# A change to a kernel

A Trainium2 kernel in Tile for eight cores. Each change is traced through the code before it is run; then its result is given, and at the end why.

## The inputs

From the reference program:

~~~python
kernel_name = 'mk_recurrent_d1_jaxref_r8_7c90e2'
~~~

The reference program's inputs, by name, type and shape, before any split over the cores:

~~~text
L0_attn_x: bfloat16 [4, 1024, 256]
L0_attn_q_w: bfloat16 [256, 256]
L0_attn_q_b: bfloat16 [256]
L0_attn_k_w: bfloat16 [256, 256]
L0_attn_k_b: bfloat16 [256]
L0_attn_v_w: bfloat16 [256, 256]
L0_attn_v_b: bfloat16 [256]
L0_attn_o_w: bfloat16 [256, 256]
L0_attn_o_b: bfloat16 [256]
L0_ffn_gate_w: bfloat16 [256, 8]
L0_ffn_fc1_w: bfloat16 [8, 256, 256]
L0_ffn_fc1_b: bfloat16 [8, 256]
L0_ffn_fc2_w: bfloat16 [8, 256, 256]
L0_ffn_fc2_b: bfloat16 [8, 256]
L0_ffn_alpha: bfloat16 [8]
~~~

## The kernel

This version passes the check below.

~~~python
from contextlib import ExitStack
import concourse.bass as bass
from concourse import mybir
F32 = mybir.dt.float32
BF16 = mybir.dt.bfloat16
U32 = mybir.dt.uint32
ACTF = mybir.ActivationFunctionType
ALU = mybir.AluOpType
ENG = mybir.EngineType
SHIFT = 38.0
EPS = 1e-5
def input_shard_spec():
    return {"L0_attn_x": (("core_a", "core_b"), None, None)}
def kernel(tc, ins, outs):
    nc = tc.nc
    out = outs[0]
    x = ins["L0_attn_x"]
    with ExitStack() as st:
        st.enter_context(nc.allow_low_precision(reason="bf16 operands, fp32 accumulation"))
        st.enter_context(nc.allow_non_contiguous_dma(reason="small bias loads"))
        sb = st.enter_context(tc.sbuf_pool(name="sb", bufs=1))
        wk = st.enter_context(tc.sbuf_pool(name="wk", bufs=2))
        pb = st.enter_context(tc.sbuf_pool(name="pb", bufs=3))
        big = st.enter_context(tc.psum_pool(name="big", bufs=3))
        sm = st.enter_context(tc.psum_pool(name="sm", bufs=1))
        dram = st.enter_context(tc.tile_pool(name="dr", bufs=1, space=bass.MemoryType.DRAM))
        xr = x[0].rearrange("(j p) d -> p j d", p=128)
        xa = sb.tile([128, 8, 256], BF16, name="xa")
        for t in range(4):
            js = slice(2 * t, 2 * t + 2)
            (nc.sync if t % 2 == 0 else nc.scalar).dma_start(out=xa[:, js, :], in_=xr[:, js, :])
        wnat = {}
        for i, n in enumerate(("q", "k", "v", "o")):
            wnat[n] = sb.tile([128, 2, 256], BF16, name=f"w{n}n")
        def load_w(eng, n):
            eng.dma_start(
                out=wnat[n][:],
                in_=ins[f"L0_attn_{n}_w"][:, :].rearrange("(c p) d -> p c d", p=128),
            )
        load_w(nc.sync, "q")
        load_w(nc.scalar, "k")
        qrow = sb.tile([1, 4, 4, 32], BF16, name="qrow")
        krow = sb.tile([1, 4, 4, 32], BF16, name="krow")
        kraw = sb.tile([1, 4, 4, 16], BF16, name="kraw")
        nc.vector.memset(qrow[:], 0.0)
        nc.vector.memset(krow[:], 0.0)
        nc.vector.memset(qrow[:, :, :, 0:1], 1.0)
        nc.vector.memset(krow[:, :, :, 17:18], 1.0)
        nc.gpsimd.dma_start(
            out=qrow[:, :, :, 1:17],
            in_=ins["L0_attn_q_b"][:].rearrange("(o t g d) -> o t g d", o=1, t=4, g=4),
        )
        nc.gpsimd.dma_start(
            out=kraw[:], in_=ins["L0_attn_k_b"][:].rearrange("(o t g d) -> o t g d", o=1, t=4, g=4)
        )
        load_w(nc.sync, "v")
        gwt = sb.tile([128, 2, 8], BF16, name="gwt")
        nc.scalar.dma_start(
            out=gwt[:], in_=ins["L0_ffn_gate_w"][:, :].rearrange("(c p) e -> p c e", p=128)
        )
        every = sb.tile([128, 4, 8, 256], BF16, name="every")
        cc = st.enter_context(
            tc.collective(replica_groups=[list(range(8))], shared_outs=[every[:]], sems=4)
        )
        pid = nc.partition_id()
        h = pid % 2
        xo = sb.tile([128, 4, 256], BF16, name="xo")
        xor = x[0].rearrange("(t p h) d -> h p t d", t=4, p=128, h=2)
        nc.scalar.dma_start(out=xo[:], in_=xor[bass.ds(h, 1)][0])
        f1 = sb.tile([128, 8, 2, 256], BF16, name="f1")
        f2 = sb.tile([128, 8, 2, 256], BF16, name="f2")
        for e in range(0, 8, 2):
            nc.sync.dma_start(
                out=f1[:, e : e + 2],
                in_=ins["L0_ffn_fc1_w"][e : e + 2].rearrange("e (c p) i -> p e c i", p=128),
            )
        fb1 = sb.tile([128, 8, 2], BF16, name="fb1")
        nc.sync.dma_start(
            out=fb1[:], in_=ins["L0_ffn_fc1_b"][:, :].rearrange("e (c p) -> p e c", p=128)
        )
        alp = sb.tile([128, 8], BF16, name="alp")
        nc.sync.dma_start(out=alp[:], in_=ins["L0_ffn_alpha"][:].partition_broadcast(128))
        vbb = sb.tile([128, 256], BF16, name="vbb")
        nc.scalar.dma_start(out=vbb[:], in_=ins["L0_attn_v_b"][:].partition_broadcast(128))
        load_w(nc.sync, "o")
        for e in range(0, 8, 4):
            nc.sync.dma_start(
                out=f2[:, e : e + 4],
                in_=ins["L0_ffn_fc2_w"][e : e + 4].rearrange("e (c p) i -> p e c i", p=128),
            )
        jlo = sb.tile([128, 128], F32, name="jlo")
        nc.gpsimd.iota(jlo[:, 0:64], [[2, 64]], base=0, channel_multiplier=0,
                       allow_small_or_imprecise_dtypes=True)
        nc.gpsimd.iota(jlo[:, 64:128], [[2, 64]], base=1, channel_multiplier=0,
                       allow_small_or_imprecise_dtypes=True)
        pidx = sb.tile([128, 1], F32, name="pidx")
        nc.gpsimd.iota(pidx[:], [[0, 1]], base=0, channel_multiplier=1,
                       allow_small_or_imprecise_dtypes=True)
        irow = sb.tile([1, 128], F32, name="irow")
        nc.gpsimd.iota(irow[:], [[2, 128]], base=0, channel_multiplier=0,
                       allow_small_or_imprecise_dtypes=True)
        idc = sb.tile([128, 128], F32, name="idc")
        nc.gpsimd.iota(idc[:], [[1, 128]], base=0, channel_multiplier=0,
                       allow_small_or_imprecise_dtypes=True)
        ident = sb.tile([128, 128], BF16, name="ident")
        nc.vector.tensor_scalar(out=ident[:], in0=idc[:], scalar1=pidx[:], scalar2=None,
                                op0=ALU.is_equal)
        hsrc = sb.tile([128, 2], F32, name="hsrc")
        nc.vector.memset(hsrc[:, 0:1], 0.0)
        nc.vector.memset(hsrc[:, 1:2], 1.0)
        hv = sb.tile([128, 1], F32, name="hv")
        nc.vector.tensor_copy(out=hv[:], in_=hsrc[:, bass.ds(h, 1)])
        nc.vector.tensor_scalar(out=jlo[:, 0:64], in0=jlo[:, 0:64], scalar1=hv[:], scalar2=None,
                                op0=ALU.add)
        nc.vector.tensor_scalar(out=jlo[:, 64:128], in0=jlo[:, 64:128], scalar1=hv[:],
                                scalar2=None, op0=ALU.subtract)
        perm = sb.tile([128, 128], BF16, name="perm")
        nc.vector.tensor_scalar(out=perm[:], in0=jlo[:], scalar1=pidx[:], scalar2=None,
                                op0=ALU.is_equal)
        one1 = sb.tile([1, 128], BF16, name="one1")
        nc.vector.memset(one1[:], 1.0)
        e17r = sb.tile([1, 4, 32], BF16, name="e17r")
        e0r = sb.tile([1, 4, 32], BF16, name="e0r")
        nc.vector.memset(e17r[:], 0.0)
        nc.vector.memset(e17r[:, :, 17:18], 1.0)
        nc.vector.memset(e0r[:], 0.0)
        nc.vector.memset(e0r[:, :, 0:1], -1.0)
        jrow16 = sb.tile([1, 128], BF16, name="jrow16")
        irow16 = sb.tile([1, 128], BF16, name="irow16")
        nc.vector.tensor_copy(out=jrow16[:], in_=jlo[0:1, :])
        nc.vector.tensor_scalar(out=irow16[:], in0=irow[:], scalar1=hv[0:1, :], scalar2=None,
                                op0=ALU.add)
        nc.vector.tensor_scalar(out=krow[:, :, :, 1:17], in0=kraw[:], scalar1=0.25, scalar2=None,
                                op0=ALU.mult)
        thr = sb.tile([128, 1], F32, name="thr")
        for g in range(4):
            nc.gpsimd.iota(thr[32 * g : 32 * g + 32, :], [[0, 1]], base=0, channel_multiplier=4,
                           allow_small_or_imprecise_dtypes=True)
        mhalf = sb.tile([128, 4], F32, name="mhalf")
        nc.vector.memset(mhalf[:], -0.5)
        mA = sb.tile([128, 2, 128], BF16, name="mA")
        mB = sb.tile([128, 2, 64], BF16, name="mB")
        def mask_consts():
            for b in range(2):
                thb = sb.tile([128, 1], F32, name=f"thb{b}")
                nc.vector.tensor_scalar(out=thb[:], in0=thr[:], scalar1=2.0 * b, scalar2=hv[:],
                                        op0=ALU.add, op1=ALU.add)
                nc.vector.tensor_scalar(out=mB[:, b, :], in0=jlo[:, 0:64], scalar1=thb[:],
                                        scalar2=None, op0=ALU.is_equal)
                nc.vector.tensor_scalar(out=mA[:, b, :], in0=jlo[:], scalar1=thb[:],
                                        scalar2=-1.0e30, op0=ALU.is_gt, op1=ALU.mult)
        par = sb.tile([128, 8], F32, name="par")
        nc.gpsimd.iota(par[:], [[1, 8]], base=0, channel_multiplier=0,
                       allow_small_or_imprecise_dtypes=True)
        wqT = sb.tile([128, 2, 16, 32], BF16, name="wqT")
        wkT = sb.tile([128, 2, 16, 32], BF16, name="wkT")
        nc.gpsimd.memset(wqT[:], 0.0)
        nc.gpsimd.memset(wkT[:], 0.0)
        VA = sb.tile([128, 8, 16, 17], BF16, name="VA")
        nc.gpsimd.memset(VA[:, :, :, 0:1], 1.0)
        ones = sb.tile([128, 128], BF16, name="ones")
        nc.gpsimd.memset(ones[:], 1.0)
        cmb = sb.tile([128, 4, 32], BF16, name="cmb")
        nc.gpsimd.memset(cmb[:], 0.0)
        cT = sb.tile([128, 4, 128], BF16, name="cT")
        nc.gpsimd.memset(cT[:], 0.0)
        fb2 = sb.tile([128, 256], BF16, name="fb2")
        nc.gpsimd.memset(fb2[:], 0.0)
        nc.gpsimd.dma_start(out=fb2[0:8, :], in_=ins["L0_ffn_fc2_b"][:, :])
        obr = sb.tile([128, 256], BF16, name="obr")
        nc.gpsimd.memset(obr[:], 0.0)
        nc.gpsimd.dma_start(out=obr[0:1, :], in_=ins["L0_attn_o_b"][:].partition_broadcast(1))
        PO = [sb.tile([128, 4, 4, 128], BF16, name=f"po{i}") for i in range(2)]
        for p_ in PO:
            nc.gpsimd.memset(p_[:], 0.0)
        st.enter_context(tc.manual_schedule(engines={ENG.PE, ENG.Activation}))
        CQ = sb.tile([128, 4, 128], F32, name="CQ")
        CK = sb.tile([128, 4, 128], F32, name="CK")
        def cq_ck():
            cp = big.tile([128, 2, 4, 128], F32, name="big", tag="big")
            for T in range(4):
                nc.tensor.matmul(out=cp[:, 0, T, :], lhsT=qrow[:, T].rearrange("o g d -> o (g d)"),
                                 rhs=one1[:], start=True, stop=False)
                nc.tensor.matmul(out=cp[:, 0, T, :], lhsT=e17r[:].rearrange("o g d -> o (g d)"),
                                 rhs=jrow16[:], start=False, stop=True)
                nc.tensor.matmul(out=cp[:, 1, T, :], lhsT=krow[:, T].rearrange("o g d -> o (g d)"),
                                 rhs=one1[:], start=True, stop=False)
                nc.tensor.matmul(out=cp[:, 1, T, :], lhsT=e0r[:].rearrange("o g d -> o (g d)"),
                                 rhs=irow16[:], start=False, stop=True)
            nc.scalar.activation(out=CQ[:], in_=cp[:, 0], func=ACTF.Copy)
            nc.scalar.activation(out=CK[:], in_=cp[:, 1], func=ACTF.Copy)
        wvT = sb.tile([128, 2, 256], BF16, name="wvT")
        woT = sb.tile([128, 2, 256], BF16, name="woT")
        def wtrans(n):
            ps = sm.tile([128, 2, 256], BF16, name="mm", tag="mm")
            for oc in range(2):
                for kc in range(2):
                    nc.tensor.transpose(
                        out=ps[:, kc, oc * 128 : (oc + 1) * 128],
                        in_=wnat[n][:, oc, kc * 128 : (kc + 1) * 128],
                        identity=ident[:],
                    )
            if n in "qk":
                nc.scalar.activation(
                    out=(wqT if n == "q" else wkT)[:, :, :, 1:17],
                    in_=ps[:].rearrange("p c (h d) -> p c h d", d=16),
                    func=ACTF.Copy, scale=1.0 if n == "q" else 0.25,
                )
            else:
                nc.scalar.activation(out=(wvT if n == "v" else woT)[:], in_=ps[:], func=ACTF.Copy)
        xn = sb.tile([128, 8, 256], BF16, name="xn")
        xnT = sb.tile([128, 2, 8, 128], BF16, name="xnT")
        QT = sb.tile([128, 4, 8, 128], BF16, name="QT")
        KT = sb.tile([128, 4, 4, 128], BF16, name="KT")
        def ln(t):
            st6 = wk.tile([128, 2, 6], F32, name="st6")
            mv = wk.tile([128, 2, 2], F32, name="mv")
            rs = wk.tile([128, 2], F32, name="rs")
            for i in range(2):
                nc.vector.bn_stats(out=st6[:, i, :], in_=xa[:, 2 * t + i, :])
                nc.vector.bn_aggr(out=mv[:, i, :], in_=st6[:, i, :])
            nc.vector.tensor_scalar(out=rs[:], in0=mv[:, :, 1], scalar1=EPS, scalar2=None,
                                    op0=ALU.add)
            nc.gpsimd.tensor_tensor(out=rs[:], in0=rs[:], in1=mhalf[:, 0:2], op=ALU.pow)
            for i in range(2):
                nc.vector.tensor_scalar(
                    out=xn[:, 2 * t + i, :], in0=xa[:, 2 * t + i, :], scalar1=mv[:, i, 0:1],
                    scalar2=rs[:, i : i + 1], op0=ALU.subtract, op1=ALU.mult,
                )
        def trans(t):
            ps = big.tile([128, 2, 2, 128], F32, name="big", tag="big")
            for kc in range(2):
                for i in range(2):
                    nc.tensor.matmul(
                        out=ps[:, kc, i, :], lhsT=xn[:, 2 * t + i, kc * 128 : (kc + 1) * 128],
                        rhs=perm[:], start=True, stop=True,
                    )
            nc.scalar.activation(out=xnT[:, :, 2 * t : 2 * t + 2, :], in_=ps[:], func=ACTF.Copy)
        def qkv(t):
            qp = big.tile([128, 4, 256], F32, name="big", tag="big")
            for T in range(4):
                for kc in range(2):
                    nc.tensor.matmul(
                        out=qp[:, T, :], lhsT=wqT[:, kc, 4 * T : 4 * T + 4, :],
                        rhs=xnT[:, kc, 2 * t : 2 * t + 2, :], start=kc == 0, stop=kc == 1,
                    )
            nc.vector.tensor_tensor(
                out=QT[:, :, 2 * t : 2 * t + 2, :],
                in0=qp[:].rearrange("p t (j c) -> p t j c", j=2),
                in1=CQ[:].unsqueeze(2).to_broadcast([128, 4, 2, 128]), op=ALU.add,
            )
            kv = big.tile([128, 2, 512], F32, name="big", tag="big")
            kp = kv[:, 0].rearrange("p (t c) -> p t c", t=4)
            for T in range(4):
                for kc in range(2):
                    nc.tensor.matmul(
                        out=kp[:, T, :], lhsT=wkT[:, kc, 4 * T : 4 * T + 4, :],
                        rhs=xnT[:, kc, 2 * t : 2 * t + 2, 0:64], start=kc == 0, stop=kc == 1,
                    )
            vp = kv[:, 1].rearrange("p (j c) -> p j c", j=2)
            for i in range(2):
                for kc in range(2):
                    nc.tensor.matmul(
                        out=vp[:, i, :], lhsT=xnT[:, kc, 2 * t + i, :], rhs=wvT[:, kc, :],
                        start=kc == 0, stop=kc == 1,
                    )
            nc.vector.tensor_tensor(out=KT[:, :, t, :], in0=kp, in1=CK[:], op=ALU.add)
            nc.vector.tensor_tensor(
                out=VA[:, 2 * t : 2 * t + 2, :, 1:17],
                in0=vp.rearrange("p j (h d) -> p j h d", d=16),
                in1=vbb[:].rearrange("p (h d) -> p h d", d=16).unsqueeze(1).to_broadcast(
                    [128, 2, 16, 16]),
                op=ALU.add,
            )
        xoT = sb.tile([128, 2, 512], BF16, name="xoT")
        G = sb.tile([128, 8, 512], BF16, name="G")
        fb1f = sb.tile([128, 8, 2], F32, name="fb1f")
        def router_pe():
            ps = big.tile([128, 2, 512], F32, name="big", tag="big")
            for kc in range(2):
                for J in range(8):
                    nc.tensor.matmul(
                        out=ps[:, kc, 64 * J : 64 * J + 64],
                        lhsT=xa[:, J, kc * 128 : (kc + 1) * 128], rhs=perm[:, 0:64],
                        start=True, stop=True)
            nc.scalar.activation(out=xoT[:], in_=ps[:], func=ACTF.Copy)
            lgp = sm.tile([128, 5, 8], F32, name="mm", tag="mm")
            for t in range(4):
                for kc in range(2):
                    nc.tensor.matmul(out=lgp[:, t, :], lhsT=xoT[:, kc, 128 * t : 128 * t + 128],
                                     rhs=gwt[:, kc, :], start=kc == 0, stop=kc == 1)
            for kc in range(2):
                nc.tensor.matmul(out=lgp[:, 4, :], lhsT=ones[:], rhs=gwt[:, kc, :],
                                 start=kc == 0, stop=kc == 1)
            return lgp
        def router_dve(lgp):
            nc.vector.tensor_copy(out=fb1f[:], in_=fb1[:])
            st2 = sb.tile([128, 4, 6], F32, name="st2")
            mv2 = sb.tile([128, 4, 2], F32, name="mv2")
            rs2 = sb.tile([128, 4], F32, name="rs2")
            for t in range(4):
                nc.vector.bn_stats(out=st2[:, t, :], in_=xo[:, t, :])
                nc.vector.bn_aggr(out=mv2[:, t, :], in_=st2[:, t, :])
            nc.vector.tensor_scalar(out=rs2[:], in0=mv2[:, :, 1], scalar1=EPS, scalar2=None,
                                    op0=ALU.add)
            nc.gpsimd.tensor_tensor(out=rs2[:], in0=rs2[:], in1=mhalf[:], op=ALU.pow)
            gs = sb.tile([128, 8], F32, name="gs")
            nc.vector.tensor_copy(out=gs[:], in_=lgp[:, 4, :])
            lg = sb.tile([128, 4, 8], F32, name="lg")
            nmg = sb.tile([128, 4, 8], F32, name="nmg")
            bc = [128, 4, 8]
            nc.vector.tensor_tensor(out=nmg[:], in0=gs[:].unsqueeze(1).to_broadcast(bc),
                                    in1=mv2[:, :, 0:1].to_broadcast(bc), op=ALU.mult)
            nc.vector.tensor_tensor(out=lg[:], in0=lgp[:, 0:4, :], in1=nmg[:], op=ALU.subtract)
            nc.vector.tensor_tensor(out=lg[:], in0=lg[:],
                                    in1=rs2[:].unsqueeze(2).to_broadcast(bc), op=ALU.mult)
            mx = sb.tile([128, 4, 8], F32, name="mx")
            mi = sb.tile([128, 4, 8], U32, name="mi")
            for t in range(4):
                nc.vector.max(out=mx[:, t, :], in_=lg[:, t, :])
                nc.vector.max_index(out=mi[:, t, :], in_max=mx[:, t, :], in_values=lg[:, t, :])
            mif = sb.tile([128, 4, 2], F32, name="mif")
            nc.vector.tensor_copy(out=mif[:], in_=mi[:, :, 0:2])
            dl = sb.tile([128, 4], F32, name="dl")
            ex = sb.tile([128, 4], F32, name="ex")
            w12 = sb.tile([128, 4, 2], F32, name="w12")
            nc.vector.tensor_tensor(out=dl[:], in0=mx[:, :, 1], in1=mx[:, :, 0], op=ALU.subtract)
            nc.scalar.activation(out=ex[:], in_=dl[:], func=ACTF.Exp)
            nc.vector.tensor_scalar(out=dl[:], in0=ex[:], scalar1=1.0, scalar2=None, op0=ALU.add)
            nc.vector.reciprocal(out=w12[:, :, 0], in_=dl[:])
            nc.vector.tensor_tensor(out=w12[:, :, 1], in0=ex[:], in1=w12[:, :, 0], op=ALU.mult)
            oh = sb.tile([128, 4, 2, 8], F32, name="oh")
            bc4 = [128, 4, 2, 8]
            nc.vector.tensor_tensor(
                out=oh[:], in0=par[:].unsqueeze(1).unsqueeze(1).to_broadcast(bc4),
                in1=mif[:].unsqueeze(3).to_broadcast(bc4), op=ALU.is_equal)
            nc.vector.tensor_tensor(out=oh[:], in0=oh[:],
                                    in1=w12[:].unsqueeze(3).to_broadcast(bc4), op=ALU.mult)
            nc.vector.tensor_tensor(out=lg[:], in0=oh[:, :, 0, :], in1=oh[:, :, 1, :], op=ALU.add)
            nc.vector.tensor_tensor(out=cmb[:, :, 0:8], in0=lg[:],
                                    in1=alp[:].unsqueeze(1).to_broadcast(bc), op=ALU.mult)
        def router_out():
            cps = sm.tile([32, 4, 128], BF16, name="mm", tag="mm")
            for t in range(4):
                nc.tensor.transpose(out=cps[:, t, :], in_=cmb[:, t, :], identity=ident[:])
            nc.vector.tensor_copy(out=cT[0:32], in_=cps[:])
            cd = dram.tile([8, 512], BF16, name="cd")
            nc.sync.dma_start(out=cd[:], in_=cT[0:8].rearrange("p t c -> p (t c)"))
            for e in range(0, 8, 4):
                nc.sync.dma_start(out=G[:, e : e + 4], in_=cd[e : e + 4, :].partition_broadcast(128))
        hT = sb.tile([128, 8, 2, 512], BF16, name="hT")
        def ffn1(e):
            hp = big.tile([128, 2, 512], F32, name="big", tag="big")
            for ic in range(2):
                for kc in range(2):
                    nc.tensor.matmul(
                        out=hp[:, ic, :], lhsT=f1[:, e, kc, ic * 128 : (ic + 1) * 128],
                        rhs=xnT[:, kc, :, 0:64], start=kc == 0, stop=kc == 1,
                    )
            for ic in range(2):
                nc.scalar.activation(out=hT[:, e, ic, :], in_=hp[:, ic, :], func=ACTF.Gelu,
                                     bias=fb1f[:, e, ic : ic + 1])
            nc.vector.tensor_tensor(
                out=hT[:, e], in0=hT[:, e], in1=G[:, e].unsqueeze(1).to_broadcast([128, 2, 512]),
                op=ALU.mult)
        gt = sb.tile([128, 4, 256], F32, name="gt")
        def ffn2(t):
            box = {}
            def first():
                box["fp"] = sm.tile([128, 256], F32, name="mm", tag="mm")
                nc.tensor.matmul(out=box["fp"][:], lhsT=cT[:, t, :], rhs=fb2[:], start=True,
                                 stop=False)
            def mid(e, ic):
                nc.tensor.matmul(
                    out=box["fp"][:], lhsT=hT[:, e, ic, 128 * t : 128 * t + 128],
                    rhs=f2[:, e, ic, :], start=False, stop=e == 7 and ic == 1)
            def last():
                th = wk.tile([128, 256], F32, name="th")
                nc.scalar.activation(out=th[:], in_=box["fp"][:], func=ACTF.Tanh, scale=0.5)
                nc.vector.scalar_tensor_tensor(out=gt[:, t, :], in0=th[:], scalar=1.0,
                                               in1=box["fp"][:], op0=ALU.add, op1=ALU.mult)
            l = [first]
            for e in range(8):
                for ic in range(2):
                    l.append(lambda e=e, ic=ic: mid(e, ic))
            l.append(last)
            return l
        oaccs = {}
        Ps = {}
        aTs = {}
        def qk_exp(t, J):
            imm = float(128 * J - 256 * t) - SHIFT
            odd = J == 2 * t + 1
            w = 64 if odd else 128
            lo = 128 - w
            P = PO[t % 2] if odd else pb.tile([128, 4, 4, 128], BF16, name="P")
            Ps[t, J] = P
            for gp in range(2):
                s = big.tile([128, 2, 512], F32, name="big", tag="big")
                for T in range(4):
                    for g2 in range(2):
                        g = 2 * gp + g2
                        nc.tensor.matmul(
                            out=s[:, g2, T * w : T * w + w],
                            lhsT=QT[32 * g : 32 * g + 32, T, J, :],
                            rhs=KT[32 * g : 32 * g + 32, T, t, lo:128],
                            start=T == 0, stop=T == 3 and J < 2 * t,
                            tile_position=(32 * g, 0), skip_group_check=True,
                        )
                if J >= 2 * t:
                    for b in range(2):
                        for g2 in range(2):
                            g = 2 * gp + g2
                            nc.tensor.matmul(
                                out=s[:, g2, 0 : 4 * w].rearrange(
                                    "p (t c) -> p t c", t=4)[:, :, 0:64],
                                lhsT=mA[32 * g : 32 * g + 32, b, :],
                                rhs=mB[32 * g : 32 * g + 32, b, :].unsqueeze(1).to_broadcast(
                                    [32, 4, 64]),
                                start=False, stop=b == 1,
                                tile_position=(32 * g, 0), skip_group_check=True,
                            )
                nc.scalar.activation(
                    out=P[:, 2 * gp : 2 * gp + 2, :, lo:128],
                    in_=s[:, :, 0 : 4 * w].rearrange("p g (t c) -> p g t c", t=4),
                    func=ACTF.Exp, bias=imm)
        def pv(t, J):
            if J == 0:
                oaccs[t] = sm.tile([128, 16, 17], F32, name="oacc", tag="oacc")
            P = Ps.pop((t, J))
            for T in range(4):
                for g in range(4):
                    hd = 4 * T + g
                    nc.tensor.matmul(
                        out=oaccs[t][:, hd, :], lhsT=P[:, g, T, :], rhs=VA[:, J, hd, :],
                        start=J == 0 and hd == 0, stop=J == 2 * t + 1, skip_group_check=True)
        def norm(t):
            oacc = oaccs[t]
            rc = wk.tile([128, 16, 1], F32, name="rc")
            nc.vector.reciprocal(out=rc[:], in_=oacc[:, :, 0:1])
            at = wk.tile([128, 16, 16], BF16, name="at")
            nc.vector.tensor_tensor(out=at[:], in0=oacc[:, :, 1:17],
                                    in1=rc[:].to_broadcast([128, 16, 16]), op=ALU.mult)
            return at
        def trans_o(t, at):
            aps = sm.tile([128, 2, 128], BF16, name="mm", tag="mm")
            atf = at[:].rearrange("p h d -> p (h d)")
            for kc in range(2):
                nc.tensor.transpose(out=aps[:, kc, :], in_=atf[:, kc * 128 : (kc + 1) * 128],
                                    identity=ident[:])
            aTs[t] = sb.tile([128, 2, 128], BF16, name=f"aT{t}")
            nc.vector.tensor_copy(out=aTs[t][:], in_=aps[:])
        def final(t):
            sp = sm.tile([128, 256], F32, name="mm", tag="mm")
            nc.tensor.matmul(out=sp[:], lhsT=onr[:], rhs=obr[:], start=True, stop=False)
            for kc in range(2):
                nc.tensor.matmul(out=sp[:], lhsT=aTs[t][:, kc, :], rhs=woT[:, kc, :], start=False,
                                 stop=kc == 1)
            v = wk.tile([128, 256], F32, name="v")
            nc.vector.scalar_tensor_tensor(out=v[:], in0=gt[:, t, :], scalar=0.5, in1=sp[:],
                                           op0=ALU.mult, op1=ALU.mult)
            ot = sb.tile([128, 256], BF16, name=f"ot{t}")
            nc.vector.tensor_tensor(out=ot[:], in0=v[:], in1=xo[:, t, :], op=ALU.add)
            n = cc.remote_dma_broadcast_einops(every[:, t], ot[:], remote_sem=cc.sems[t],
                                               repeat="R p f -> S p R f")
            cc.wait_inc(cc.sems[t], n, acquire=[every[:, t]])
            orr = out[:, :, :].rearrange("b (t p h) d -> t p b (h d)", t=4, p=128, h=2)
            nc.sync.dma_start(out=orr[t], in_=every[:, t].rearrange("p (b h) d -> p b (h d)", h=2))
        onr = ones
        ln(0)
        wtrans("q")
        trans(0)
        wtrans("k")
        ln(1)
        cq_ck()
        wtrans("v")
        trans(1)
        qkv(0)
        ln(2)
        mask_consts()
        qk_exp(0, 0)
        ln(3)
        trans(2)
        trans(3)
        qk_exp(0, 1)
        pv(0, 0)
        lgp = router_pe()
        router_dve(lgp)
        qkv(1)
        pv(0, 1)
        at = norm(0)
        router_out()
        qk_exp(1, 0)
        trans_o(0, at)
        qkv(2)
        qk_exp(1, 1)
        pv(1, 0)
        wtrans("o")
        qk_exp(1, 2)
        pv(1, 1)
        qkv(3)
        qk_exp(1, 3)
        pv(1, 2)
        ffn1(0)
        pv(1, 3)
        at = norm(1)
        for e in range(1, 8):
            ffn1(e)
            if e == 1:
                trans_o(1, at)
        units = [(2, J) for J in range(6)] + [(3, J) for J in range(8)]
        fill = ffn2(0)
        fill.append(lambda: final(0))
        fill += ffn2(1)
        fill.append(lambda: final(1))
        fill += ffn2(2)
        fill3 = ffn2(3)
        prev = None
        box = {}
        for k, (t, J) in enumerate(units):
            qk_exp(t, J)
            if prev is not None:
                pv(*prev)
                if prev == (2, 5):
                    box["at"] = norm(2)
            take = 7 if k < 2 else 9
            if k == 8:
                while fill:
                    fill.pop(0)()
                trans_o(2, box["at"])
            elif k == 9:
                final(2)
                fill = fill3
            for _ in range(min(take if t < 3 else 5, len(fill))):
                fill.pop(0)()
            prev = (t, J)
        pv(*prev)
        at = norm(3)
        while fill:
            fill.pop(0)()
        trans_o(3, at)
        final(3)
~~~

## The check

Each version is built for the chip and then run in the instruction-level simulator with its race detector on. The run must end, and the outputs must be finite and agree with the reference within bounds. A version can fail by a data race, a semaphore race, a deadlock, NaN or inf, wrong values, a read of memory that it has not written, or a refusal by the build. The simulator fills memory that was never written with NaN and refuses most reads of bytes that still belong to an earlier tile. Tile gives a tile its slot at its first write; tiles of one tag take their slots in the order in which the code first writes them, while other ready work may be reordered; a deadlock over slots is found when the kernel is built.

## Change 1, to the kernel above

~~~diff
--- before.py
+++ after.py
@@ -24,6 +24,8 @@
         big = st.enter_context(tc.psum_pool(name="big", bufs=3))
         sm = st.enter_context(tc.psum_pool(name="sm", bufs=1))
         dram = st.enter_context(tc.tile_pool(name="dr", bufs=1, space=bass.MemoryType.DRAM))
+        st.enter_context(tc.manual_schedule(
+            engines={ENG.PE, ENG.Activation, ENG.DVE, ENG.Pool}))
         xr = x[0].rearrange("(j p) d -> p j d", p=128)
         xa = sb.tile([128, 8, 256], BF16, name="xa")
         for t in range(4):
@@ -88,58 +90,67 @@
                 out=f2[:, e : e + 4],
                 in_=ins["L0_ffn_fc2_w"][e : e + 4].rearrange("e (c p) i -> p e c i", p=128),
             )
+        def iota(ap, pat, base=0, cm=0):
+            nc.gpsimd.iota(ap, pat, base=base, channel_multiplier=cm,
+                           allow_small_or_imprecise_dtypes=True)
+        pidx = sb.tile([128, 1], F32, name="pidx")
+        idc = sb.tile([128, 128], F32, name="idc")
         jlo = sb.tile([128, 128], F32, name="jlo")
-        nc.gpsimd.iota(jlo[:, 0:64], [[2, 64]], base=0, channel_multiplier=0,
-                       allow_small_or_imprecise_dtypes=True)
-        nc.gpsimd.iota(jlo[:, 64:128], [[2, 64]], base=1, channel_multiplier=0,
-                       allow_small_or_imprecise_dtypes=True)
-        pidx = sb.tile([128, 1], F32, name="pidx")
-        nc.gpsimd.iota(pidx[:], [[0, 1]], base=0, channel_multiplier=1,
-                       allow_small_or_imprecise_dtypes=True)
         irow = sb.tile([1, 128], F32, name="irow")
-        nc.gpsimd.iota(irow[:], [[2, 128]], base=0, channel_multiplier=0,
-                       allow_small_or_imprecise_dtypes=True)
-        idc = sb.tile([128, 128], F32, name="idc")
-        nc.gpsimd.iota(idc[:], [[1, 128]], base=0, channel_multiplier=0,
-                       allow_small_or_imprecise_dtypes=True)
+        thr = sb.tile([128, 1], F32, name="thr")
+        par = sb.tile([128, 8], F32, name="par")
+        mhalf = sb.tile([128, 4], F32, name="mhalf")
+        hsrc = sb.tile([128, 2], F32, name="hsrc")
+        wqT = sb.tile([128, 2, 16, 32], BF16, name="wqT")
+        wkT = sb.tile([128, 2, 16, 32], BF16, name="wkT")
+        VA = sb.tile([128, 8, 16, 17], BF16, name="VA")
+        ones = sb.tile([128, 128], BF16, name="ones")
+        cmb = sb.tile([128, 4, 32], BF16, name="cmb")
+        cT = sb.tile([128, 4, 128], BF16, name="cT")
+        fb2 = sb.tile([128, 256], BF16, name="fb2")
+        obr = sb.tile([128, 256], BF16, name="obr")
+        PO = [sb.tile([128, 4, 4, 128], BF16, name=f"po{i}") for i in range(2)]
+        one1 = sb.tile([1, 128], BF16, name="one1")
+        e17r = sb.tile([1, 4, 32], BF16, name="e17r")
+        e0r = sb.tile([1, 4, 32], BF16, name="e0r")
         ident = sb.tile([128, 128], BF16, name="ident")
+        hv = sb.tile([128, 1], F32, name="hv")
+        perm = sb.tile([128, 128], BF16, name="perm")
+        jrow16 = sb.tile([1, 128], BF16, name="jrow16")
+        irow16 = sb.tile([1, 128], BF16, name="irow16")
+        mA = sb.tile([128, 2, 128], BF16, name="mA")
+        mB = sb.tile([128, 2, 64], BF16, name="mB")
+        iota(pidx[:], [[0, 1]], cm=1)
+        iota(idc[:], [[1, 128]])
+        iota(jlo[:, 0:64], [[2, 64]])
+        iota(jlo[:, 64:128], [[2, 64]], base=1)
+        nc.vector.memset(hsrc[:, 0:1], 0.0)
+        nc.vector.memset(hsrc[:, 1:2], 1.0)
+        nc.vector.memset(mhalf[:], -0.5)
+        nc.vector.memset(wqT[:], 0.0)
         nc.vector.tensor_scalar(out=ident[:], in0=idc[:], scalar1=pidx[:], scalar2=None,
                                 op0=ALU.is_equal)
-        hsrc = sb.tile([128, 2], F32, name="hsrc")
-        nc.vector.memset(hsrc[:, 0:1], 0.0)
-        nc.vector.memset(hsrc[:, 1:2], 1.0)
-        hv = sb.tile([128, 1], F32, name="hv")
-        nc.vector.tensor_copy(out=hv[:], in_=hsrc[:, bass.ds(h, 1)])
-        nc.vector.tensor_scalar(out=jlo[:, 0:64], in0=jlo[:, 0:64], scalar1=hv[:], scalar2=None,
-                                op0=ALU.add)
-        nc.vector.tensor_scalar(out=jlo[:, 64:128], in0=jlo[:, 64:128], scalar1=hv[:],
-                                scalar2=None, op0=ALU.subtract)
-        perm = sb.tile([128, 128], BF16, name="perm")
-        nc.vector.tensor_scalar(out=perm[:], in0=jlo[:], scalar1=pidx[:], scalar2=None,
-                                op0=ALU.is_equal)
-        one1 = sb.tile([1, 128], BF16, name="one1")
-        nc.vector.memset(one1[:], 1.0)
-        e17r = sb.tile([1, 4, 32], BF16, name="e17r")
-        e0r = sb.tile([1, 4, 32], BF16, name="e0r")
-        nc.vector.memset(e17r[:], 0.0)
-        nc.vector.memset(e17r[:, :, 17:18], 1.0)
-        nc.vector.memset(e0r[:], 0.0)
-        nc.vector.memset(e0r[:, :, 0:1], -1.0)
-        jrow16 = sb.tile([1, 128], BF16, name="jrow16")
-        irow16 = sb.tile([1, 128], BF16, name="irow16")
-        nc.vector.tensor_copy(out=jrow16[:], in_=jlo[0:1, :])
-        nc.vector.tensor_scalar(out=irow16[:], in0=irow[:], scalar1=hv[0:1, :], scalar2=None,
-                                op0=ALU.add)
-        nc.vector.tensor_scalar(out=krow[:, :, :, 1:17], in0=kraw[:], scalar1=0.25, scalar2=None,
-                                op0=ALU.mult)
-        thr = sb.tile([128, 1], F32, name="thr")
-        for g in range(4):
-            nc.gpsimd.iota(thr[32 * g : 32 * g + 32, :], [[0, 1]], base=0, channel_multiplier=4,
-                           allow_small_or_imprecise_dtypes=True)
-        mhalf = sb.tile([128, 4], F32, name="mhalf")
-        nc.vector.memset(mhalf[:], -0.5)
-        mA = sb.tile([128, 2, 128], BF16, name="mA")
-        mB = sb.tile([128, 2, 64], BF16, name="mB")
+        nc.gpsimd.memset(wkT[:], 0.0)
+        nc.gpsimd.memset(one1[:], 1.0)
+        nc.gpsimd.memset(e17r[:], 0.0)
+        nc.gpsimd.memset(e17r[:, :, 17:18], 1.0)
+        nc.gpsimd.memset(e0r[:], 0.0)
+        nc.gpsimd.memset(e0r[:, :, 0:1], -1.0)
+        iota(irow[:], [[2, 128]])
+        def c_perm():
+            nc.vector.tensor_copy(out=hv[:], in_=hsrc[:, bass.ds(h, 1)])
+            nc.vector.tensor_scalar(out=jlo[:, 0:64], in0=jlo[:, 0:64], scalar1=hv[:],
+                                    scalar2=None, op0=ALU.add)
+            nc.vector.tensor_scalar(out=jlo[:, 64:128], in0=jlo[:, 64:128], scalar1=hv[:],
+                                    scalar2=None, op0=ALU.subtract)
+            nc.vector.tensor_scalar(out=perm[:], in0=jlo[:], scalar1=pidx[:], scalar2=None,
+                                    op0=ALU.is_equal)
+        def c_rows():
+            nc.vector.tensor_copy(out=jrow16[:], in_=jlo[0:1, :])
+            nc.vector.tensor_scalar(out=irow16[:], in0=irow[:], scalar1=hv[0:1, :], scalar2=None,
+                                    op0=ALU.add)
+            nc.vector.tensor_scalar(out=krow[:, :, :, 1:17], in0=kraw[:], scalar1=0.25,
+                                    scalar2=None, op0=ALU.mult)
         def mask_consts():
             for b in range(2):
                 thb = sb.tile([128, 1], F32, name=f"thb{b}")
@@ -149,31 +160,22 @@
                                         scalar2=None, op0=ALU.is_equal)
                 nc.vector.tensor_scalar(out=mA[:, b, :], in0=jlo[:], scalar1=thb[:],
                                         scalar2=-1.0e30, op0=ALU.is_gt, op1=ALU.mult)
-        par = sb.tile([128, 8], F32, name="par")
-        nc.gpsimd.iota(par[:], [[1, 8]], base=0, channel_multiplier=0,
-                       allow_small_or_imprecise_dtypes=True)
-        wqT = sb.tile([128, 2, 16, 32], BF16, name="wqT")
-        wkT = sb.tile([128, 2, 16, 32], BF16, name="wkT")
-        nc.gpsimd.memset(wqT[:], 0.0)
-        nc.gpsimd.memset(wkT[:], 0.0)
-        VA = sb.tile([128, 8, 16, 17], BF16, name="VA")
-        nc.gpsimd.memset(VA[:, :, :, 0:1], 1.0)
-        ones = sb.tile([128, 128], BF16, name="ones")
-        nc.gpsimd.memset(ones[:], 1.0)
-        cmb = sb.tile([128, 4, 32], BF16, name="cmb")
-        nc.gpsimd.memset(cmb[:], 0.0)
-        cT = sb.tile([128, 4, 128], BF16, name="cT")
-        nc.gpsimd.memset(cT[:], 0.0)
-        fb2 = sb.tile([128, 256], BF16, name="fb2")
-        nc.gpsimd.memset(fb2[:], 0.0)
-        nc.gpsimd.dma_start(out=fb2[0:8, :], in_=ins["L0_ffn_fc2_b"][:, :])
-        obr = sb.tile([128, 256], BF16, name="obr")
-        nc.gpsimd.memset(obr[:], 0.0)
-        nc.gpsimd.dma_start(out=obr[0:1, :], in_=ins["L0_attn_o_b"][:].partition_broadcast(1))
-        PO = [sb.tile([128, 4, 4, 128], BF16, name=f"po{i}") for i in range(2)]
-        for p_ in PO:
-            nc.gpsimd.memset(p_[:], 0.0)
-        st.enter_context(tc.manual_schedule(engines={ENG.PE, ENG.Activation}))
+        def pool1():
+            for g in range(4):
+                iota(thr[32 * g : 32 * g + 32, :], [[0, 1]], cm=4)
+            nc.gpsimd.memset(VA[:, :, :, 0:1], 1.0)
+        def pool2():
+            nc.gpsimd.memset(PO[0][:, :, :, 0:64], 0.0)
+            nc.gpsimd.memset(ones[:], 1.0)
+            iota(par[:], [[1, 8]])
+        def pool3():
+            nc.gpsimd.memset(cmb[:], 0.0)
+            nc.gpsimd.memset(cT[:], 0.0)
+            nc.gpsimd.memset(fb2[:], 0.0)
+            nc.gpsimd.dma_start(out=fb2[0:8, :], in_=ins["L0_ffn_fc2_b"][:, :])
+            nc.gpsimd.memset(obr[:], 0.0)
+            nc.gpsimd.dma_start(out=obr[0:1, :], in_=ins["L0_attn_o_b"][:].partition_broadcast(1))
+            nc.gpsimd.memset(PO[1][:, :, :, 0:64], 0.0)
         CQ = sb.tile([128, 4, 128], F32, name="CQ")
         CK = sb.tile([128, 4, 128], F32, name="CK")
         def cq_ck():
@@ -212,7 +214,8 @@
         xnT = sb.tile([128, 2, 8, 128], BF16, name="xnT")
         QT = sb.tile([128, 4, 8, 128], BF16, name="QT")
         KT = sb.tile([128, 4, 4, 128], BF16, name="KT")
-        def ln(t):
+        lnb = {}
+        def ln_stats(t):
             st6 = wk.tile([128, 2, 6], F32, name="st6")
             mv = wk.tile([128, 2, 2], F32, name="mv")
             rs = wk.tile([128, 2], F32, name="rs")
@@ -222,6 +225,9 @@
             nc.vector.tensor_scalar(out=rs[:], in0=mv[:, :, 1], scalar1=EPS, scalar2=None,
                                     op0=ALU.add)
             nc.gpsimd.tensor_tensor(out=rs[:], in0=rs[:], in1=mhalf[:, 0:2], op=ALU.pow)
+            lnb[t] = (mv, rs)
+        def ln_apply(t):
+            mv, rs = lnb[t]
             for i in range(2):
                 nc.vector.tensor_scalar(
                     out=xn[:, 2 * t + i, :], in0=xa[:, 2 * t + i, :], scalar1=mv[:, i, 0:1],
@@ -236,20 +242,24 @@
                         rhs=perm[:], start=True, stop=True,
                     )
             nc.scalar.activation(out=xnT[:, :, 2 * t : 2 * t + 2, :], in_=ps[:], func=ACTF.Copy)
-        def qkv(t):
-            qp = big.tile([128, 4, 256], F32, name="big", tag="big")
+        qps = {}
+        kvs = {}
+        def q_mm(t):
+            qp = qps[t] = big.tile([128, 4, 256], F32, name="big", tag="big")
             for T in range(4):
                 for kc in range(2):
                     nc.tensor.matmul(
                         out=qp[:, T, :], lhsT=wqT[:, kc, 4 * T : 4 * T + 4, :],
                         rhs=xnT[:, kc, 2 * t : 2 * t + 2, :], start=kc == 0, stop=kc == 1,
                     )
+        def q_ev(t):
             nc.vector.tensor_tensor(
                 out=QT[:, :, 2 * t : 2 * t + 2, :],
-                in0=qp[:].rearrange("p t (j c) -> p t j c", j=2),
+                in0=qps[t][:].rearrange("p t (j c) -> p t j c", j=2),
                 in1=CQ[:].unsqueeze(2).to_broadcast([128, 4, 2, 128]), op=ALU.add,
             )
-            kv = big.tile([128, 2, 512], F32, name="big", tag="big")
+        def kv_mm(t):
+            kv = kvs[t] = big.tile([128, 2, 512], F32, name="big", tag="big")
             kp = kv[:, 0].rearrange("p (t c) -> p t c", t=4)
             for T in range(4):
                 for kc in range(2):
@@ -264,10 +274,14 @@
                         out=vp[:, i, :], lhsT=xnT[:, kc, 2 * t + i, :], rhs=wvT[:, kc, :],
                         start=kc == 0, stop=kc == 1,
                     )
-            nc.vector.tensor_tensor(out=KT[:, :, t, :], in0=kp, in1=CK[:], op=ALU.add)
+        def k_ev(t):
+            nc.vector.tensor_tensor(
+                out=KT[:, :, t, :], in0=kvs[t][:, 0].rearrange("p (t c) -> p t c", t=4),
+                in1=CK[:], op=ALU.add)
+        def v_ev(t):
             nc.vector.tensor_tensor(
                 out=VA[:, 2 * t : 2 * t + 2, :, 1:17],
-                in0=vp.rearrange("p j (h d) -> p j h d", d=16),
+                in0=kvs[t][:, 1].rearrange("p (j h d) -> p j h d", j=2, d=16),
                 in1=vbb[:].rearrange("p (h d) -> p h d", d=16).unsqueeze(1).to_broadcast(
                     [128, 2, 16, 16]),
                 op=ALU.add,
@@ -467,47 +481,72 @@
             orr = out[:, :, :].rearrange("b (t p h) d -> t p b (h d)", t=4, p=128, h=2)
             nc.sync.dma_start(out=orr[t], in_=every[:, t].rearrange("p (b h) d -> p b (h d)", h=2))
         onr = ones
-        ln(0)
+        ln_stats(0)
+        c_perm()
+        pool1()
+        ln_apply(0)
         wtrans("q")
         trans(0)
+        ln_stats(1)
+        q_mm(0)
+        c_rows()
         wtrans("k")
-        ln(1)
         cq_ck()
         wtrans("v")
+        pool2()
+        ln_apply(1)
+        kv_mm(0)
+        q_ev(0)
         trans(1)
-        qkv(0)
-        ln(2)
+        k_ev(0)
         mask_consts()
         qk_exp(0, 0)
-        ln(3)
+        ln_stats(2)
+        v_ev(0)
+        qk_exp(0, 1)
+        ln_apply(2)
+        q_mm(1)
         trans(2)
+        pv(0, 0)
+        kv_mm(1)
+        q_ev(1)
+        ln_stats(3)
+        k_ev(1)
+        v_ev(1)
+        pool3()
+        pv(0, 1)
+        ln_apply(3)
+        at = norm(0)
+        qk_exp(1, 0)
         trans(3)
-        qk_exp(0, 1)
-        pv(0, 0)
         lgp = router_pe()
-        router_dve(lgp)
-        qkv(1)
-        pv(0, 1)
-        at = norm(0)
-        router_out()
-        qk_exp(1, 0)
-        trans_o(0, at)
-        qkv(2)
         qk_exp(1, 1)
         pv(1, 0)
-        wtrans("o")
+        trans_o(0, at)
+        q_mm(2)
+        router_dve(lgp)
         qk_exp(1, 2)
+        q_ev(2)
         pv(1, 1)
-        qkv(3)
+        router_out()
+        kv_mm(2)
         qk_exp(1, 3)
+        k_ev(2)
+        v_ev(2)
         pv(1, 2)
         ffn1(0)
+        q_mm(3)
         pv(1, 3)
         at = norm(1)
-        for e in range(1, 8):
+        q_ev(3)
+        ffn1(1)
+        trans_o(1, at)
+        kv_mm(3)
+        k_ev(3)
+        v_ev(3)
+        wtrans("o")
+        for e in range(2, 8):
             ffn1(e)
-            if e == 1:
-                trans_o(1, at)
         units = [(2, J) for J in range(6)] + [(3, J) for J in range(8)]
         fill = ffn2(0)
         fill.append(lambda: final(0))
~~~

### Trace

1. The hunks in order.
 - The PE and Activation `manual_schedule` moves to the top and gains `ENG.DVE, ENG.Pool`.
 - Constants: tiles are declared first, then iotas and memsets. `wqT` moves to Vector; `one1`, `e17r` and `e0r` move to GpSimd. `c_perm` and `c_rows` wrap the `hv`, `jlo`, `perm`, `jrow16`, `irow16` and `krow` work.
 - `pool1`, `pool2` and `pool3` hold the rest of the Pool constants. The `PO` memsets shrink to columns 0:64.
 - `ln` splits into `ln_stats` and `ln_apply` (tags `st6`, `mv`, `rs`, two bufs).
 - `qkv` splits into `q_mm`, `q_ev`, `kv_mm`, `k_ev` and `v_ev` (tag `big`, three bufs).
 - The main sequence is reordered. This moves first writes in tags `big`, `mm` and `oacc`.

2. What the first hunk means. In the old kernel DVE and Pool were free to be reordered. Now DVE, Pool, PE and ACT all execute in the order in which the code writes their instructions. A wait on one engine therefore also holds everything written later on that engine. Slot releases have to be checked for cycles per engine.

3. Constants: is each byte written before its first read? `pidx` and `idc` precede `ident`. `jlo` and both `hsrc` columns precede `c_perm`. `irow` is filled before `c_rows`. `thr` comes in `pool1`, before `mask_consts`. `ones` and `par` come in `pool2`, before `router_pe` and `router_dve`. `cmb`, `cT`, `fb2` and `obr` come in `pool3`, before the router's writes and `ffn2`. `mhalf` precedes the first pow. Every one has a writer; the memsets and iotas target SBUF, which both engines may write.

4. Does the narrower `PO` memset leave bytes unwritten? `pv` reads `P[:, g, T, :]`, all 128 columns. For odd J, `w = 64` and `lo = 64`, so the Exp writes 64:128, and the memset covers 0:64. `PO[0]` is zeroed in `pool2`, before `qk_exp(0, 1)`. `PO[1]` is zeroed in `pool3`, before `qk_exp(1, 3)`. J = 5 and J = 7 reuse the same halves. Closed.

5. LN tiles: stats 0, apply 0, stats 1, apply 1, stats 2, apply 2, stats 3, apply 3. With two slots, the third `mv` needs the first released, and its last reader is `ln_apply(0)`, written earlier on DVE. Pool's pow for t waits only on DVE's add for t, and `ln_apply(t)` waits on that pow. No cycle.

6. Tag `big`, three slots of 4 KiB. First trip: `trans(0)`, `qp0`, `cp`, `kv0`, `trans(1)`, then two `s` tiles. While `qk_exp(0, 0)` runs, `kv0` is still owed `v_ev(0)`, written later. On DVE, what stands before `v_ev(0)` is `k_ev(0)`, `mask_consts` and `ln_stats(2)`, none of which reads an `s` tile. PE could at worst wait; nothing on DVE waits back. Middle trip: `qp1`, `trans(2)`, `kv1` hold three slots, and `trans(2)` is drained by ACT. This tag shows no cycle through these trips.

7. Tag `oacc`, one slot. `oaccs[0]` is last read in `norm(0)`, written before `pv(1, 0)`, which first writes `oaccs[1]`. `norm(0)` on DVE needs only `pv(0, 1)` on PE, which is earlier. Closed.

8. Tag `mm`, one slot (`sm` has `bufs=1`). First writers in code order: `wtrans("q")`, `wtrans("k")`, `wtrans("v")`, each drained by ACT at once; then `lgp` in `router_pe`; then the next one. The new sequence reads:
 `lgp = router_pe()`, `qk_exp(1, 1)`, `pv(1, 0)`, `trans_o(0, at)`, `q_mm(2)`, `router_dve(lgp)`.
 So the tile after `lgp` is `aps` of `trans_o(0, at)`, while the reads of `lgp` stand in `router_dve`, written after it.

9. Question: does DVE get to those reads by itself, as in step 6? The readers of `lgp` are `nc.vector.tensor_copy(out=gs[:], in_=lgp[:, 4, :])` and the subtract `in0=lgp[:, 0:4, :]`, both on DVE. Ahead of them on DVE, from `trans_o`, stands `nc.vector.tensor_copy(out=aTs[t][:], in_=aps[:])`. That copy needs PE's `nc.tensor.transpose(out=aps[:, kc, :], ...)`. The transpose is the first write to `aps` and needs the single `mm` slot, still held by `lgp` until its DVE reads are done.

10. The cycle is: PE transpose into `aps` → release of `lgp` → DVE `gs` copy and subtract → (DVE program order) `aTs[0]` copy → PE transpose into `aps`. With DVE in the manual set, the `aTs[0]` copy cannot be passed. In the old order `router_dve(lgp)` came straight after `router_pe()`, so the reads of `lgp` preceded `trans_o(0, at)`.

11. Could another slot serve? `sm` gives tag `mm` one buffer, and `lgp` and `aps` both carry `tag="mm"`. `oacc` is another tag. PSUM is full in any case: `big` 3 × 2 banks, `mm` 1, `oacc` 1, together the 8 banks that the Trainium skill's PSUM page gives. No alternative.

12. Remaining places, briefly. `router_out`'s `cps` follows `router_dve`. `wtrans("o")` follows `trans_o(1, at)`, whose copy on DVE precedes it. The `ffn2`/`final` order is unchanged. No second cycle is seen in these.

13. Weighing. The reads before writes, the `PO` halves, and tags `big` and `oacc` close as far as traced. The one-slot `mm` cycle at `trans_o(0, at)` is fixed by program order on PE and DVE and holds on every schedule. Since a deadlock over slots is found when the kernel is built, the forecast is that the build reports a deadlock before any value is computed.

Verdict before the run: it deadlocks (chance of passing: 3 in 100).

### Result

The version deadlocked.

~~~text
concourse.bass_interp.DeadlockException: Deadlock detected!
Tile mm_588 (needed by I-589, InstMatmult from kernel.py::463) is waiting for a slot of tag 'mm' (without tag= or offset=, a tile's tag is its name) of pool 'sm' (bufs=1); all of that tag's slots are held by mm_539.
If the tiles on a line above must be live at the same time, raise bufs= for their tag or give some of them another tag.
Core 0, ins I-590, InstMatmult from kernel.py::463 deadlocked waiting for instruction I-589, InstMatmult from kernel.py::463 to start in instruction I-590
Core 0, ins I-592, InstTensorCopy from kernel.py::466 deadlocked waiting for instruction I-589, InstMatmult from kernel.py::463 to complete in instruction I-592
Core 0, ins I-592, InstTensorCopy from kernel.py::466 deadlocked waiting for instruction I-590, InstMatmult from kernel.py::463 to complete in instruction I-592
Core 0, ins I-594, InstMatmult from kernel.py::251 deadlocked waiting for instruction I-590, InstMatmult from kernel.py::463 to start in instruction I-594
Core 0, ins I-595, InstMatmult from kernel.py::251 deadlocked waiting for instruction I-594, InstMatmult from kernel.py::251 to start in instruction I-595
Core 0, ins I-596, InstMatmult from kernel.py::251 deadlocked waiting for instruction I-595, InstMatmult from kernel.py::251 to start in instruction I-596
Core 0, ins I-598, InstMatmult from kernel.py::251 deadlocked waiting for instruction I-595, InstMatmult from concourse/kernel
~~~

## Trying a fix

Steps 9 and 10 found it. mm_588, needed by I-589 at kernel.py::463, is `aps` of `trans_o(0, at)`; mm_539, the holder, is `lgp`; I-592 at 466 is the `aTs[0]` copy. `trans_o(0, at)` must follow `router_dve(lgp)`. The message is cut at its end.

~~~diff
--- before.py
+++ after.py
@@ -523,7 +523,7 @@
         qk_exp(1, 1)
         pv(1, 0)
-        trans_o(0, at)
         q_mm(2)
         router_dve(lgp)
+        trans_o(0, at)
         qk_exp(1, 2)
         q_ev(2)
~~~

Both DVE reads of `lgp` now precede the `aTs[0]` copy, so the one `mm` slot frees before the transpose needs it. `cps` follows with `aps` already read. In tag `big`, `qp` of `q_mm(2)` stays until `q_ev(2)`, and two of three slots remain for the `s` tiles. `at` has two buffers, and `norm(1)` comes later. The remaining risk is a second fault in the full manual order that the deadlock hid; a recount of the later `mm` and `oacc` tiles shows none. Chance of passing: 87 in 100.

The patched version passed the check.

The run confirms that the new order ends with values inside the bounds in the simulator; the patched version was not run on a chip. The patch cures the fault and keeps `ENG.DVE` under `manual_schedule`. It gives up the early `aTs[0]` copy, which now stands behind all of `router_dve`, its wait for the Exp on ACT included, though the slot needs only the two reads of `lgp`. The printed code shows no other place to mend.

## Why change 1 failed

A one-slot tile is released only after its last accesses, which for `lgp` are its two DVE reads. On an engine kept in code order, those accesses must stand before any instruction that depends on the next tile's first write. The rule comes from `bufs=1` and from Tile's first writes in code order. Before the change, `router_dve(lgp)` came directly after `router_pe()`, and DVE was outside `manual_schedule`, so its ready reads could also be reordered.

On a chip. The build stops while the instructions are being ordered, so no program exists and nothing reaches a chip.

The trace in hindsight. The forecast of the deadlock was right, and steps 8 to 10 decided it; the order on DVE that they add comes from the code. Step 4's "For odd J" is too wide: `w = 64` holds only where `J == 2 * t + 1`, so not in `qk_exp(1, 1)`; its conclusion stands. Recounted: `big` is 3 tiles of two banks, `mm` and `oacc` one bank each, 8 in all. Step 6 followed tag `big` only through its first and middle trips, and step 12 called the rest clean without a hand run. The patched version runs through those later parts with one slot for `mm` and three for `big`, and no second cycle appeared.

To carry over. When an engine is added to `manual_schedule` or calls on such an engine are reordered, check for each tag of n slots that the last uses of a tile do not depend, through data or through the fixed order of an engine, on the first write of the tile n places later in that tag. With one slot that is the next tile.
